# A change to a kernel

A Trainium2 kernel in raw Bass. Each change is traced through the code before it is run; then its result is given, and at the end why.

## The inputs

The reference program's inputs, by name, type and shape:

~~~text
x: float32 [2, 512, 512]
ctx_512: float32 [2, 1024, 128]
L0_xattn_Wq: float32 [2048, 512]
L0_xattn_w_kc_q: float32 [16, 128, 384]
L0_xattn_w_kc_kv: float32 [16, 128, 128]
L0_xattn_W_qr: float32 [16, 384, 64]
L0_xattn_W_kr: float32 [16, 128, 64]
L0_xattn_Wo: float32 [512, 2048]
L0_ffn_gate_w: float32 [2048, 512]
L0_ffn_gate_b: float32 [2048]
L0_ffn_val_w: float32 [2048, 512]
L0_ffn_val_b: float32 [2048]
L0_ffn_out_w: float32 [512, 2048]
L0_ffn_out_b: float32 [512]
~~~

## The kernel

This version passes the check below. Parts that the changes do not touch are left out, as marked.

~~~python
from contextlib import ExitStack
import numpy as np
import concourse.bass as bass
from concourse import mybir
ALU = mybir.AluOpType
ACT = mybir.ActivationFunctionType
AX = mybir.AxisListType.X
F32 = mybir.dt.float32
F32R = mybir.dt.float32r
BF16 = mybir.dt.bfloat16
P = 128
B, S, L = 2, 512, 1024
D = 512
H, K, DC, DQ, R = 16, 128, 128, 384, 64
HID = 2048
KD = D // P
CQ = DQ // P
U = S // P
# ... lines 19 to 24 stand in the diff
    return ("part", k, n, group)
SCORE = ("S",)
A0, A1, V1, V0, C0, C1 = ("A", 0, "next"), ("A", 1, "next"), ("V", 1, "last"), ("V", 0), ("C", 0, "next"), ("C", 1, "next")
STEPS = (
    (SCORE, part(0, 2, A0), ("T", 7, 0, "last"), part(1, 2, A0), ("T", 7, 1, "last")),
    (SCORE, ("K", 1, 0), part(0, 4, V1), ("B", 0, 0, "next"), part(1, 4, V1), ("B", 0, 1, "next"),
# ... lines 31 to 43 left out
SPLIT_KINDS = "ACKMVT"
LONG_KINDS = "ACV"
RING = 3
class Head:
    def __init__(self, number, i=None):
        self.number, self.i = number, i
    def after(self, per_head, count):
        fixed = self.number * per_head + count
        return fixed if self.i is None else self.i * (2 * per_head) + fixed
    def plus(self, n):
        return Head(self.number + n, self.i)
# ... lines 55 to 60 left out
def steps_of(first=False, last=False):
# ... lines 62 to 70 left out
def count(groups, kinds):
    return sum(g[0] in kinds for g in groups)
# ... lines 73 to 78 left out
    def __init__(self, head, kind="middle"):
        self.head, self.kind = head, kind
        self.first, self.last = kind == "first", kind == "last"
# ... lines 82 to 107 left out
        at, bank = self.order.index(group), self.bank[group]
# ... lines 109 to 112 left out
        order = [g for g, _ in self.before]
        mine = group[:-1] if self.first else group
        return order.index(mine) + 1 - len(order)
WQ, WC, WRK, WVO = range(4)
LOTS = (D, DQ, CQ * R + R, D + DC)
# ... lines 118 to 122 left out
        last = nc.vector.bn_aggr(mv[:, u, :], stats[:, u, :])
# ... lines 124 to 131 left out
def attention_setup(nc, x_in, ctx_in, cos_k, sin_k, cos_q, sin_q, t):
    with ExitStack() as ctx:
        sb = lambda name, shape, dt=F32: ctx.enter_context(nc.sbuf_tensor(name, shape, dt))
        sem = lambda name: ctx.enter_context(nc.semaphore(name))
        normed = sb("normed", [P, NU, D])
# ... lines 137 to 142 left out
        mv = sb("mv", [P, NU, 2])
        root = sb("root", [P, NU])
        var_eps = sb("var_eps", [P, NU])
        rstd = sb("rstd", [P, NU])
        tmp = sb("tmp", [P, NU])
# ... lines 148 to 151 left out
        chain, normed_ready = sem("chain"), sem("normed_ready")
# ... lines 153 to 161 left out
        with nc.Block() as block:
            @block.sync
            def _(sp):
                sp.dma_start(kv[:], ctx_in.rearrange("b (c p) d -> p (b c) d", p=P)).then_inc(kv_loaded, 16)
                sp.dma_start(tab_cos[:], cos_k).then_inc(tables, 16)
                sp.dma_start(tab_sin[:], sin_k).then_inc(tables, 16)
                sp.dma_start(t["cos"][:], cos_q).then_inc(q_tables, 16)
                sp.dma_start(t["sin"][:], sin_q).then_inc(q_tables, 16)
                sp.wait_ge(q_tables, 32)
            @block.gpsimd
            def _(pool):
# ... lines 173 to 179 left out
                half = DC // 2
# ... lines 181 to 198 left out
            def _(act):
                x_tiles = x_in.rearrange("b (u p) d -> p (b u) d", p=P)
                for q in range(4):
                    act.dma_start(t["acc"][:, 2 * q:2 * q + 2, :], x_tiles[:, 2 * q:2 * q + 2, :]).then_inc(x_loaded, 16)
                act.wait_ge(var_ready, 1)
                nc.scalar.activation(root[:], var_eps[:], ACT.Sqrt).then_inc(root_ready, 1)
                for n in range(TILES):
                    act.wait_ge(turned_full, n + 1)
                    out = x_slot(t["x_hi"], n) if n < NU else k_slot(t["kt_hi"], n - NU)
                    nc.scalar.copy(out, tile_of(turned, n)).then_inc(turned_hi, 1)
            @block.vector
            def _(dve):
                links = [0]
                def link(ins):
                    links[0] += 1
                    ins.then_inc(chain, 1)
                    dve.wait_ge(chain, links[0])
# ... lines 216 to 219 left out
                for u in range(NU):
                    nc.vector.tensor_scalar(normed[:, u, :], t["acc"][:, u, :], mv[:, u, 0:1], rstd[:, u:u + 1],
                                            ALU.subtract, ALU.mult).then_inc(normed_ready, 1)
                for n in range(TILES):
                    dve.wait_ge(turned_hi, n + 1)
                    hi, out = ((x_slot(t["x_hi"], n), x_slot(t["x_lo"], n)) if n < NU else
                               (k_slot(t["kt_hi"], n - NU), k_slot(t["kt_lo"], n - NU)))
                    nc.vector.tensor_tensor(out, tile_of(turned, n), hi.bitcast(F32), ALU.subtract).then_inc(turned_lo, 1)
            @block.tensor
            def _(pe):
                pe.wait_ge(ident_ready, 2)
                for n in range(TILES):
                    if n < NU:
                        pe.wait_ge(normed_ready, n + 1)
                    else:
                        pe.wait_ge(kv_rotated, (n - NU) // (TILES // 2 - NU // 2) + 1)
                    if n >= 6:
                        pe.wait_ge(turned_lo, n - 5)
                    for c in range(4):
                        src = (normed[:, n, c * P:(c + 1) * P] if n < NU else
# ... lines 240 to 261 stand in the diff
        pt = [sb(f"pt_{x}", [P, LC, S], F32R) for x in ("hi", "lo")]
        cv = [sb(f"cv_{x}", [P, S], F32R) for x in ("hi", "lo")]
        neg_max, sums, inv = sb("neg_max", [P, NU]), sb("sums", [P, NU]), sb("inv", [P, NU])
        scores = ps("scores", [P, 2, L])
        banks = ps("banks", [P, RING + 1, 512])
        loaded = sem("loaded")
        split_hi = sem("split_hi")
        wq_ready, wc_ready, wr_ready, wk_ready = sem("wq_ready"), sem("wc_ready"), sem("wr_ready"), sem("wk_ready")
        wv_ready, wo_ready = sem("wv_ready"), sem("wo_ready")
        rot_sum, rot_hi, rot_ready = sem("rot_sum"), sem("rot_hi"), sem("rot_ready")
# ... lines 272 to 283 stand in the diff
            if group[-1] == "next":
                return p.head.plus(1), group[:-1]
            if group[-1] == "last":
                return p.head.plus(-1), group[:-1]
            return p.head, group
        def turned_at(group):
            _, u, half = group
# ... lines 291 to 299 stand in the diff
                        sp.wait_ge(wo_ready, h.after(1, 0))
                elif lot == WC:
                    sp.wait_ge(wq_ready, h.after(1, 1))
                elif lot == WRK:
                    sp.wait_ge(wc_ready, h.after(1, 1))
                else:
                    sp.wait_ge(wk_ready, h.after(1, 1))
                src = pack[bass.ds(h.after(4, lot), 1), :, 0:LOTS[lot]].rearrange("o p n -> (o p) n")
                sp.dma_start(load[:, 0:LOTS[lot]], src).then_inc(loaded, 16)
            def prepare(p):
                for lot in (WQ, WC, WRK, WVO):
                    load_lot(p.head, lot)
# ... lines 312 to 325 stand in the diff
                if h.i is not None:
                    apart()
                nc.gpsimd.tensor_scalar(dst[0], src, 1.0, 0.0, ALU.mult, ALU.add).then_inc(split_hi, 1)
                pool.wait_ge(split_hi, h.after(6, nth + 1))
                return nc.gpsimd.tensor_tensor(dst[1], src, dst[0].bitcast(F32), ALU.subtract)
            def lot_loaded(h, lot):
                pool.wait_ge(loaded, h.after(64, 16 * (lot + 1)))
            def split_wq(h):
                lot_loaded(h, WQ)
                split(h, 0, [w[:].rearrange("p c k -> p (c k)") for w in wq], load[:, 0:D]).then_inc(wq_ready, 1)
            def split_wc(h):
                lot_loaded(h, WC)
                split(h, 1, [w[:] for w in wc], load[:, 0:DQ]).then_inc(wc_ready, 1)
# ... lines 339 to 349 left out
            def rotate(h, b, c, rot_free):
                n = 3 * b + c
                total, hi, lo = rot_cos[:, c, :], rot[0][:, c, :], rot[1][:, c, :]
                nc.gpsimd.tensor_tensor(total, total, rot_sin[:, c, :], ALU.add).then_inc(rot_sum, 1)
# ... lines 354 to 358 left out
                nc.gpsimd.tensor_scalar(hi, total, 1.0, 0.0, ALU.mult, ALU.add).then_inc(rot_hi, 1)
                pool.wait_ge(rot_hi, h.after(6, n + 1))
                nc.gpsimd.tensor_tensor(lo, total, hi.bitcast(F32), ALU.subtract).then_inc(rot_ready, 1)
            def prepare(p):
                split_wq(p.head)
                split_wc(p.head)
                split_wr_wk(p.head)
                split_wv_wo(p.head)
                for b in range(B):
                    for c in range(CQ):
                        pool.wait_ge(group_read, p.full(("B", b, max(c, 1))))
                        rotate(p.head, b, c, p.full(("C", 0)) if b else None)
# ... lines 371 to 378 stand in the diff
                    rotate(nxt, 0, c, None)
                pool.wait_ge(group_full, p.full(("K", 1, 1)))
                split_wr_wk(nxt)
                pool.wait_ge(group_full, p.full(("M",)))
                split_wv_wo(nxt)
                for c in range(CQ):
                    pool.wait_ge(group_read, p.full(("B", 1, max(c, 1), "next")))
# ... lines 386 to 394 stand in the diff
                kind, src = group[0], banks[:, p.bank[marked], :]
                if kind == "A":
                    out = q[0][:]
                elif kind == "C":
                    out = qr[:, group[1], :]
                elif kind == "K":
                    out = kr[0][:, group[1], group[2] * 512:(group[2] + 1) * 512]
                elif kind == "M":
                    out = m[0][:]
                elif kind == "V":
                    out = cv[0][:]
                else:
                    out, src = pt[0][turned_at(group)], rows3(src)
                nc.scalar.copy(out, src).then_inc(group_hi, 1)
            def exponentials(p, u):
                act.wait_ge(max_ready, p.head.after(NU, u + 1))
                if u >= 2:
                    act.wait_ge(group_full, p.full(("T", u - 2, 1)))
                elif not p.first:
                    act.wait_ge(group_full, p.read(p.earlier(("T", 6, 1))) if u == 0 else p.full(("T", 7, 1, "last")))
                nc.scalar.activation(probs[:, u % 2, :], scores[:, u % 2, :], ACT.Exp, bias=neg_max[:, u:u + 1],
                                     accum_out=sums[:, u:u + 1]).then_inc(exp_ready, 1)
            def outside(p):
                for g in p.order:
                    if g[0] in SPLIT_KINDS:
                        high_part(p, g)
            def period(p):
                for u, step in enumerate(p.steps):
                    for item in step:
                        if item == SCORE:
# ... lines 425 to 433 stand in the diff
                src = banks[:, bank, :]
                if kind in SPLIT_KINDS:
                    dve.wait_ge(group_hi, p.hi(marked))
                    if kind == "C":
                        low = qr[R:2 * R, group[1], :]
                        return nc.vector.tensor_tensor(low, banks[R:2 * R, bank, :], low.bitcast(F32), ALU.subtract)
# ... lines 440 to 447 left out
                    else:
                        pair, src = [x[turned_at(group)] for x in pt], rows3(src)
                    return nc.vector.tensor_tensor(pair[1], src, pair[0].bitcast(F32), ALU.subtract)
                if kind == "B":
                    _, b, c = group
# ... lines 453 to 456 left out
                    nc.vector.tensor_tensor(rot_cos[:, c, :], src, t["cos"][:, c, :], ALU.mult)
                    if c < 2:
                        return nc.vector.tensor_tensor(rot_sin[:, 1 - c, :], src, t["sin"][:, c, :], ALU.mult)
                    nc.vector.tensor_tensor(rot_sin[0:64, c, :], banks[64:128, bank, :], t["sin"][64:128, c, :], ALU.mult)
                    return nc.vector.tensor_tensor(rot_sin[64:128, c, :], banks[0:64, bank, :], t["sin"][0:64, c, :], ALU.mult)
                _, b, j = group
                if j == 0:
                    dve.wait_ge(exp_ready, h.after(NU, U * (b + 1)))
                    nc.vector.reciprocal(inv[:, U * b:U * (b + 1)], sums[:, U * b:U * (b + 1)]).then_inc(inv_ready, 1)
# ... lines 466 to 468 left out
                return nc.vector.scalar_tensor_tensor(out=t["acc"][:, u, :], in0=src, scalar=inv[:, u:u + 1],
                                                      in1=t["acc"][:, u, :], op0=ALU.mult, op1=ALU.add)
            def row_max(h, u):
                dve.wait_ge(scores_full, h.after(NU, u + 1))
                nc.vector.tensor_reduce(neg_max[:, u:u + 1], scores[:, u % 2, :], AX, ALU.max,
                                        negate=True).then_inc(max_ready, 1)
            def outside(p):
                for g in p.order:
                    take_out(p, g).then_inc(group_read, 1)
            def period(p):
                for u, step in enumerate(p.steps):
                    for item in step:
                        if item == SCORE:
                            row_max(p.head, u)
# ... lines 483 to 490 stand in the diff
                return mm
            def products(p, marked, k=0, parts=1):
                h, group = owner(p, marked)
                kind, out = group[0], banks[:, p.bank[marked], :]
                mark = marked[len(group):]
                free = p.bank_free(marked)
# ... lines 497 to 537 left out
                else:
                    _, u, half = group
# ... lines 540 to 542 left out
                        mm = nc.tensor.transpose(out[:, c * P:(c + 1) * P], probs[:, u % 2, at:at + P], t["ident"][:])
                if k == parts - 1:
                    mm.then_inc(group_full, 1)
            def score_tile(p, u):
# ... lines 547 to 551 left out
                else:
                    pe.wait_ge(group_read, p.read(p.earlier(("K", 0, 1, "next")), p.earlier(C0)))
# ... lines 554 to 560 left out
            def outside(p):
                for g in p.order:
                    products(p, g)
            def period(p):
                for u, step in enumerate(p.steps):
                    for item in step:
                        if item == SCORE:
                            score_tile(p, u)
                        elif item[0] == "part":
                            products(p, item[3], item[1], item[2])
# ... lines 571 to 670 stand in the diff
                    if u >= 2:
                        pe.wait_ge(xt_ready, u - 1)
                    for c in range(KD):
# ... lines 674 to 684 stand in the diff
                def link(ins):
# ... lines 686 to 744 stand in the diff
        sem = lambda name: ctx.enter_context(nc.semaphore(name))
        NH = HID // 512
        NP = 2 * NH
        HC = HID // P
        gate, val, sigma = sb("gate", [P, HID]), sb("val", [P, HID]), sb("sigma", [P, HID])
# ... lines 750 to 756 left out
        gv_full, gv_read = sem("gv_full"), sem("gv_read")
        silu_ready, hidden_ready, h_range = sem("silu_ready"), sem("hidden_ready"), sem("h_range")
        h_lifted, h_rounded = sem("h_lifted"), sem("h_rounded")
        ht_full, ht_ready, out_full, out_done, stored = sem("ht_full"), sem("ht_ready"), sem("out_full"), sem("out_done"), sem("stored")
# ... lines 761 to 763 left out
        def run(engine, tile, after):
            tile(Head(0), 0)
            tile(Head(1), 1)
            with engine.Fori(0, (NU - 2) // 2) as i:
                for odd in range(2):
                    tile(Head(2 + odd, i), 2)
            after(Head(NU - 2), Head(NU - 1))
        def acc(u):
# ... lines 772 to 776 left out
        block = ctx.enter_context(nc.Block())
        @block.tensor
        def _(pe):
# ... lines 780 to 790 left out
                    mm = nc.tensor.transpose(ps_h[:, c * P:(c + 1) * P], h_quant[:, c * P:(c + 1) * P], t["ident_b"][:])
# ... lines 792 to 804 left out
            def after(h6, h7):
                for h in (h6, h7):
                    turn(h)
                    contract(h)
            run(pe, tile, after)
        @block.vector
        def _(dve):
            def scale(h, n, before):
                dst, b, sc = ((gate, t["gate_b"], t["x_gate"]), (val, t["val_b"], t["x_val"]))[n % 2]
# ... lines 814 to 819 left out
            def range_of(h):
                one = slice(h.number % 2, h.number % 2 + 1)
# ... lines 822 to 827 left out
                nc.vector.tensor_scalar(h_out[:, one], h_gamma[:, one], t["gamma"][:, 2:3], None, ALU.mult)
                nc.vector.reciprocal(h_scale[:, one], h_gamma[:, one]).then_inc(h_range, 1)
            def round_down(h):
                dve.wait_ge(h_lifted, h.after(1, 1))
                nc.vector.tensor_scalar(h_quant[:], hidden[:, h.number % 2, :], MAGIC + 127, MAGIC, ALU.min,
                                        ALU.subtract).then_inc(h_rounded, 1)
# ... lines 834 to 837 left out
            def finish(h):
                one = slice(h.number % 2, h.number % 2 + 1)
                dve.wait_ge(out_full, h.after(1, 1))
                tile = acc(h.after(1, 0))
                nc.vector.scalar_tensor_tensor(out=tile, in0=ps_o[:], scalar=h_out[:, one],
                                               in1=tile, op0=ALU.mult, op1=ALU.add).then_inc(out_done, 1)
# ... lines 844 to 854 left out
            def after(h6, h7):
                copy_ht(h6)
                range_of(h7)
                finish(h6)
                round_down(h7)
                copy_ht(h7)
                finish(h7)
            run(dve, tile, after)
        @block.scalar
        def _(act):
            def silu(h, n, before):
                act.wait_ge(gv_read, h.after(NP, 2 * n + 1))
                nc.scalar.activation(sigma[:, part_of(n)], gate[:, part_of(n)], ACT.Silu).then_inc(silu_ready, 1)
            def lift(h):
                s = h.number % 2
                act.wait_ge(h_range, h.after(3, 3))
                nc.scalar.activation(hidden[:, s, :], hidden[:, s, :], ACT.Identity, bias=t["magic"][:],
                                     scale=h_scale[:, s:s + 1]).then_inc(h_lifted, 1)
            def tile(h, before):
                for n in range(NH):
                    silu(h, n, before)
                    if before and n == 1:
                        lift(h.plus(-1))
            run(act, tile, lambda h6, h7: lift(h7))
        @block.gpsimd
        def _(pool):
            def tile(h, before):
                for n in range(NH):
                    pool.wait_ge(silu_ready, h.after(NH, n + 1))
                    pool.wait_ge(gv_read, h.after(NP, 2 * n + 2))
                    if before == 2 and n == 0:
                        pool.wait_ge(h_rounded, h.after(1, -1))
                    nc.gpsimd.tensor_tensor(hidden[:, h.number % 2, part_of(n)], sigma[:, part_of(n)],
                                            val[:, part_of(n)], ALU.mult).then_inc(hidden_ready, 1)
            run(pool, tile, lambda h6, h7: None)
        @block.sync
        def _(sp):
            def tile(h, before):
                if before == 2:
                    store(h.plus(-2))
            def store(h):
                sp.wait_ge(out_done, h.after(1, 1))
                dst = out_tiles[bass.ds(h.after(1, 0), 1), :, :].rearrange("o p d -> (o p) d")
                sp.dma_start(dst, acc(h.after(1, 0))).then_inc(stored, 16)
            def after(h6, h7):
                store(h6)
                store(h7)
                sp.wait_ge(stored, 16 * NU)
            run(sp, tile, after)
def xattn_ffn(nc, x, ctx_in, pack, gate_w, val_w, out_w, gate_b, val_b, out_b,
              cos_q, sin_q, cos_k, sin_k, out):
# ... lines 906 to 929 stand in the diff
    f = np.arange(length, dtype=np.float32)[:, None] * inv[None, :]
    sin, cos = (np.repeat(g(f), 2, axis=-1).astype(np.float32) for g in (np.sin, np.cos))
    signed = np.concatenate([-sin[:, :dim // 2], sin[:, dim // 2:]], axis=-1)
    return cos, signed
ORDER = np.concatenate([np.arange(0, 128), np.arange(192, 320), np.arange(128, 192), np.arange(320, 384)])
def kernel(**inputs):
# ... lines 936 to 938 left out
    wq = w["L0_xattn_Wq"].reshape(H, K, KD, P).transpose(0, 3, 2, 1).reshape(H, P, D)
    wo = w["L0_xattn_Wo"].reshape(D, H, K).transpose(1, 2, 0)
    wc = w["L0_xattn_w_kc_q"][:, :, ORDER]
    wr = w["L0_xattn_W_qr"][:, ORDER, :].reshape(H, CQ, P, R).transpose(0, 2, 1, 3).reshape(H, P, CQ * R)
    wrk = np.concatenate([wr, w["L0_xattn_W_kr"]], axis=2)
    wvo = np.concatenate([wo, w["L0_xattn_w_kc_kv"]], axis=2)
    pack = np.zeros((H + 1, 4, P, max(LOTS)), np.float32)
    for lot, a in enumerate((wq, wc, wrk, wvo)):
# ... lines 947 to 969 left out
~~~

## The check

Each version is built for the chip and then run in the instruction-level simulator with its race detector on. The run must end, and the outputs must be finite and agree with the reference within bounds. A version can fail by a data race, a semaphore race, a deadlock, NaN or inf, wrong values, a read of memory that it has not written, or a refusal by the build. The simulator fills memory that was never written with NaN and refuses most reads of bytes that still belong to an earlier tile. The race detector takes semaphore waits and drains, with what follows from them, as order. Queue order serves between TensorE's matmuls and transposes, except in the row-tile case below; on another engine it does not order a compute instruction's write after an earlier compute instruction's read, whatever the distance. It also counts as data races, when nothing orders them, two engines on one PSUM bank and 32-partition quadrant, reads included; two matmuls from different row tiles of one tiling mode into one bank and quadrant; and two Pool instructions in which different Q7 cores both read or both write the same 16 partitions, the cores being counted from each operand's start partition. A wait on an engine's compute instruction covers its earlier compute instructions. Most reads of SBUF or PSUM bytes last written under another tensor's name are refused, padding included.

## Change 1, to the kernel above

~~~diff
--- before.py
+++ after.py
@@ -19,6 +19,10 @@
 NU = B * U
 LC = L // P
 NK = B * LC
+RAW_PARTS = 4
+RAW_LOTS = 3 * RAW_PARTS
+RAW_WIDTH = HID * KD // RAW_PARTS
+RAW_EARLY = 10
 EPS = 1e-5
 MAGIC = 1.5 * 2.0 ** 23
 def part(k, n, group):
@@ -240,22 +244,27 @@
                                kv_cos[:, (n - NU) * 4 + c, :])
                         mm = nc.tensor.transpose(turned[:, n % 6, c * P:(c + 1) * P], src, t["ident"][:])
                     mm.then_inc(turned_full, 1)
-def attention_heads(nc, pack, t):
+def raw_lot(sources, n):
+    src = sources[n // RAW_PARTS]
+    k = src.shape[1] // RAW_PARTS
+    return src[:, n % RAW_PARTS * k:(n % RAW_PARTS + 1) * k, :]
+def attention_heads(nc, pack, sources, t, early, raw):
     with ExitStack() as ctx:
         sb = lambda name, shape, dt=F32: ctx.enter_context(nc.sbuf_tensor(name, shape, dt))
         sem = lambda name: ctx.enter_context(nc.semaphore(name))
         ps = lambda name, shape: ctx.enter_context(nc.psum_tensor(name, shape, F32))
-        load = sb("load", [P, max(LOTS)])
-        wq = [sb(f"wq_{x}", [P, KD, K], F32R) for x in ("hi", "lo")]
-        wc = [sb(f"wc_{x}", [P, DQ], F32R) for x in ("hi", "lo")]
-        wr = [sb(f"wr_{x}", [P, CQ, 2, R], F32R) for x in ("hi", "lo")]
+        sbe = lambda name, shape, dt=F32: early.enter_context(nc.sbuf_tensor(name, shape, dt, side="right"))
+        load = sbe("load", [P, max(LOTS)])
+        wq = [sbe(f"wq_{x}", [P, KD, K], F32R) for x in ("hi", "lo")]
+        wc = [sbe(f"wc_{x}", [P, DQ], F32R) for x in ("hi", "lo")]
+        wr = [sbe(f"wr_{x}", [P, CQ, 2, R], F32R) for x in ("hi", "lo")]
         wk = [sb(f"wk_{x}", [P, 1, 2, R], F32R) for x in ("hi", "lo")]
         wv = [sb(f"wv_{x}", [P, DC], F32R) for x in ("hi", "lo")]
         wo = [sb(f"wo_{x}", [P, D], F32R) for x in ("hi", "lo")]
         m = [sb(f"m_{x}", [P, D], F32R) for x in ("hi", "lo")]
-        q = [sb(f"q_{x}", [P, S], F32R) for x in ("hi", "lo")]
-        rot_cos, rot_sin = sb("rot_cos", [P, CQ, S]), sb("rot_sin", [P, CQ, S])
-        rot = [sb(f"rot_{x}", [P, CQ, S], F32R) for x in ("hi", "lo")]
+        q = [sbe(f"q_{x}", [P, S], F32R) for x in ("hi", "lo")]
+        rot_cos, rot_sin = sbe("rot_cos", [P, CQ, S]), sbe("rot_sin", [P, CQ, S])
+        rot = [sbe(f"rot_{x}", [P, CQ, S], F32R) for x in ("hi", "lo")]
         qr = sb("qr", [P, B, S], F32R)
         kr = [sb(f"kr_{x}", [P, B, L], F32R) for x in ("hi", "lo")]
         probs = sb("probs", [P, 2, L])
@@ -272,12 +281,15 @@
         group_full, group_hi, group_read = sem("group_full"), sem("group_hi"), sem("group_read")
         scores_full, max_ready, exp_ready = sem("scores_full"), sem("max_ready"), sem("exp_ready")
         inv_ready = sem("inv_ready")
-        def run(engine, prepare, period, finish):
+        raw_loaded = [sem(f"raw_loaded{n}") for n in range(RAW_EARLY)]
+        summed = sem("summed")
+        def most_heads(engine, prepare, period, finish):
             prepare(Period(Head(0), "prepare"))
             period(Period(Head(0), "first"))
             with engine.Fori(0, (H - 2) // 2) as i:
                 for odd in range(2):
                     period(Period(Head(1 + odd, i)))
+        def last_head(engine, prepare, period, finish):
             period(Period(Head(H - 1), "last"))
             finish(Period(Head(H - 1), "finish"))
         def owner(p, group):
@@ -291,9 +303,7 @@
             return (slice(None), slice(4 * half, 4 * half + 4), slice(u % U * P, (u % U + 1) * P))
         def rows3(x):
             return x.rearrange("p (c s) -> p c s", c=4)
-        block = ctx.enter_context(nc.Block())
-        @block.sync
-        def _(sp):
+        def sync_heads(sp):
             def load_lot(h, lot):
                 if lot == WQ:
                     if h.i is not None or h.number:
@@ -312,14 +322,12 @@
                 for lot in (WQ, WC, WRK):
                     load_lot(p.head.plus(1), lot)
             def period(p):
-                if p.last:
-                    return
                 load_lot(p.head.plus(1), WVO)
                 for lot in (WQ, WC, WRK):
                     load_lot(p.head.plus(2), lot)
-            run(sp, prepare, period, lambda p: sp.wait_ge(loaded, p.head.after(64, 16 * (4 + 3))))
-        @block.gpsimd
-        def _(pool):
+            most_heads(sp, prepare, period, None)
+            sp.wait_ge(loaded, Head(H - 1).after(64, 16 * (4 + 3)))
+        def gpsimd_heads(pool):
             def apart():
                 pool.nop(nofuse=True)
             def split(h, nth, dst, src):
@@ -371,8 +379,6 @@
                 split_wq(p.head.plus(1))
                 split_wc(p.head.plus(1))
             def period(p):
-                if p.last:
-                    return
                 nxt = p.head.plus(1)
                 for c in range(CQ):
                     pool.wait_ge(group_read, p.full(("B", 0, max(c, 1), "next")))
@@ -386,9 +392,8 @@
                     rotate(nxt, 1, c, p.full(C0))
                 split_wq(p.head.plus(2))
                 split_wc(p.head.plus(2))
-            run(pool, prepare, period, lambda p: None)
-        @block.scalar
-        def _(act):
+            most_heads(pool, prepare, period, None)
+        def scalar_heads(act, run):
             def high_part(p, marked):
                 act.wait_ge(group_full, p.full(marked))
                 _, group = owner(p, marked)
@@ -425,9 +430,23 @@
                             exponentials(p, u)
                         elif done_by(item) and done_by(item)[0] in SPLIT_KINDS:
                             high_part(p, done_by(item))
-            run(act, outside, period, outside)
-        @block.vector
-        def _(dve):
+                    if p.last and u:
+                        add_up(u - 1)
+            def finish(p):
+                for g in p.order:
+                    if g[0] == "V":
+                        for n in range(U * B - 1, RAW_EARLY):
+                            add_up(n)
+                    if g[0] in SPLIT_KINDS:
+                        high_part(p, g)
+            def add_up(n):
+                act.wait_ge(raw_loaded[n], 16)
+                if n:
+                    act.wait_ge(summed, n)
+                nc.scalar.activation(t["scratch"][:], t["raw_early"][:, n, :], ACT.Abs,
+                                     accum_out=t["partial"][:, n:n + 1]).then_inc(summed, 1)
+            run(act, outside, period, finish)
+        def vector_heads(dve, run):
             def take_out(p, marked):
                 h, group = owner(p, marked)
                 bank, kind = p.bank[marked], group[0]
@@ -483,8 +502,7 @@
                         elif done_by(item):
                             take_out(p, done_by(item)).then_inc(group_read, 1)
             run(dve, outside, period, outside)
-        @block.tensor
-        def _(pe):
+        def tensor_heads(pe, run):
             def three(out, ws, xs, first=True, last=True):
                 for n, (a, c) in enumerate(((0, 0), (0, 1), (1, 0))):
                     mm = nc.tensor.matmul(out, ws[a], xs[c], start=first and n == 0, stop=last and n == 2)
@@ -571,100 +589,147 @@
                         else:
                             products(p, item)
             run(pe, outside, period, outside)
-def ffn_weights(nc, gate_w, val_w, out_w, gate_b, val_b, out_b, t):
+        with nc.Block() as block:
+            @block.sync
+            def _(sp):
+                sync_heads(sp)
+            @block.gpsimd
+            def _(pool):
+                gpsimd_heads(pool)
+            @block.scalar
+            def _(act):
+                scalar_heads(act, most_heads)
+            @block.vector
+            def _(dve):
+                vector_heads(dve, most_heads)
+            @block.tensor
+            def _(pe):
+                tensor_heads(pe, most_heads)
+        early.close()
+        t["raw_early"] = raw.enter_context(nc.sbuf_tensor("raw_early", [P, RAW_EARLY, RAW_WIDTH], F32, side="right"))
+        t["scratch"] = sb("scratch", [P, RAW_WIDTH], BF16)
+        with nc.Block() as block:
+            @block.sync
+            def _(sp):
+                for n in range(RAW_EARLY):
+                    src = raw_lot(sources, n)
+                    dst = t["raw_early"][:, n, :].rearrange("p (c n) -> p c n", c=src.shape[1])
+                    sp.dma_start(dst, src).then_inc(raw_loaded[n], 16)
+            @block.scalar
+            def _(act):
+                scalar_heads(act, last_head)
+            @block.vector
+            def _(dve):
+                vector_heads(dve, last_head)
+            @block.tensor
+            def _(pe):
+                tensor_heads(pe, last_head)
+def ffn_weights(nc, sources, gate_b, val_b, out_b, t):
     with ExitStack() as ctx:
         sb = lambda name, shape, dt=F32: ctx.enter_context(nc.sbuf_tensor(name, shape, dt))
         sem = lambda name: ctx.enter_context(nc.semaphore(name))
-        PARTS, WIDTH = 4, HID * KD // 4
-        LOTS_ALL = 3 * PARTS
-        adds = ["scalar" if n % 3 else "vector" for n in range(LOTS_ALL)]
-        rounds = [("scalar", "vector", "gpsimd", "scalar")[n % PARTS] for n in range(LOTS_ALL)]
-        raw = sb("raw", [P, LOTS_ALL, WIDTH])
-        scratch = sb("scratch", [P, 2, WIDTH], BF16)
-        partial, partial3 = sb("partial", [P, LOTS_ALL]), sb("partial3", [P, 3])
+        by_pool = (3, 7, 9)
+        by_act = [n for n in range(RAW_LOTS) if n not in by_pool]
+        late = range(RAW_EARLY, RAW_LOTS)
+        LO, HI = 0, NU // 2
+        raw_late = sb("raw_late", [P, len(late), RAW_WIDTH])
+        partial3, inv_gamma = sb("partial3", [P, 3]), sb("inv_gamma", [P, 3])
         ones, minus_magic = sb("ones", [P, P]), sb("minus_magic", [P, 1])
-        inv_gamma = sb("inv_gamma", [P, 3])
         stats, root, mv = sb("stats2", [P, NU, 6]), sb("root2", [P, NU]), sb("mv2", [P, NU, 2])
-        var_eps, tmp, rstd = sb("var_eps2", [P, NU]), sb("tmp2", [P, NU]), sb("rstd2", [P, NU])
-        normed = sb("normed2", [P, 2, D])
+        var_eps, tmp, rstd, shift = (sb(n, [P, NU]) for n in ("var_eps2", "tmp2", "rstd2", "shift"))
+        normed = sb("normed2", [P, NU, D])
         quant = sb("quant", [P, 2, D], BF16)
         x_max, x_scale = sb("x_max", [P, NU]), sb("x_scale", [P, NU])
         total = ctx.enter_context(nc.psum_tensor("total", [P, 3], F32))
         ps_x = ctx.enter_context(nc.psum_tensor("ps_x", [P, 2, 1024], BF16))
-        loaded = [sem(f"raw_loaded{n}") for n in range(LOTS_ALL)]
+        loaded = [sem(f"late_loaded{n}") for n in late]
         biases, ones_ready, total_ready, chain = sem("biases"), sem("ones_ready"), sem("total_ready"), sem("chain2")
-        summed_act, summed_dve, partial_ready = sem("summed_act"), sem("summed_dve"), sem("partial_ready")
-        gamma_ready, lifted, clipped, ternary = sem("gamma_ready"), sem("lifted"), sem("clipped"), sem("ternary_ready")
-        own_act, own_pool = sem("own_act"), sem("own_pool")
+        late_sum_act, late_sum_dve, partial_ready, gamma_ready = sem("late_sum_act"), sem("late_sum_dve"), sem("partial_ready"), sem("gamma_ready")
+        lifted, dropped, ternary = sem("lifted"), sem("dropped"), sem("ternary_ready")
+        pool_lifted, pool_clipped = sem("pool_lifted"), sem("pool_clipped")
         stats_seen, var_ready, root_ready = sem("stats_seen2"), sem("var_ready2"), sem("root_ready2")
+        shift_ready, normed_ready, scale_ready, x_lifted = sem("shift_ready"), sem("normed_ready2"), sem("scale_ready"), sem("x_lifted")
         quant_ready, xt_full, xt_ready, ident_b, biased = sem("quant_ready"), sem("xt_full"), sem("xt_ready"), sem("ident_b"), sem("biased")
-        normed_all = sem("normed_all")
-        sources = [w.rearrange("(c p) n -> p c n", p=P) for w in (gate_w, val_w, out_w)]
-        def lots(who):
-            return [n for n in range(LOTS_ALL) if rounds[n] == who]
+        def lot(n):
+            return raw_late[:, n - RAW_EARLY, :] if n in late else t["raw_early"][:, n, :]
         def ternary_lot(n):
-            return t["ternary"][:, n // PARTS, n % PARTS * WIDTH:(n % PARTS + 1) * WIDTH]
+            return t["ternary"][:, n // RAW_PARTS, n % RAW_PARTS * RAW_WIDTH:(n % RAW_PARTS + 1) * RAW_WIDTH]
         with nc.Block() as block:
             @block.sync
             def _(sp):
-                for n in range(LOTS_ALL):
-                    src = sources[n // PARTS]
-                    k = src.shape[1] // PARTS
-                    dst = raw[:, n, :].rearrange("p (c n) -> p c n", c=k)
-                    sp.dma_start(dst, src[:, n % PARTS * k:(n % PARTS + 1) * k, :]).then_inc(loaded[n], 16)
+                for k, n in enumerate(late):
+                    src = raw_lot(sources, n)
+                    sp.dma_start(lot(n).rearrange("p (c n) -> p c n", c=src.shape[1]), src).then_inc(loaded[k], 16)
                 sp.dma_start(t["out_b"][:], out_b.partition_broadcast(P)).then_inc(biases, 16)
                 sp.dma_start(t["gate_b"][:], gate_b.partition_broadcast(P)).then_inc(biases, 16)
                 sp.dma_start(t["val_b"][:], val_b.partition_broadcast(P)).then_inc(biases, 16)
             @block.gpsimd
             def _(pool):
+                nc.gpsimd.memset(ones[:], 1.0)
                 nc.gpsimd.memset(t["magic"][:], MAGIC)
-                nc.gpsimd.memset(minus_magic[:], -MAGIC)
-                nc.gpsimd.memset(ones[:], 1.0).then_inc(ones_ready, 1)
+                nc.gpsimd.memset(minus_magic[:], -MAGIC).then_inc(ones_ready, 1)
                 nc.gpsimd.tensor_copy(t["ident_b"][:], t["ident"][:]).then_inc(ident_b, 1)
+                def lift_and_clip(k, n):
+                    w = n // RAW_PARTS
+                    pool.wait_ge(gamma_ready, w + 1)
+                    nc.gpsimd.tensor_scalar(lot(n), lot(n), inv_gamma[:, w:w + 1], MAGIC, ALU.mult,
+                                            ALU.add).then_inc(pool_lifted, 1)
+                    pool.wait_ge(pool_lifted, k + 1)
+                    nc.gpsimd.tensor_scalar(lot(n), lot(n), MAGIC + 1, MAGIC - 1, ALU.min,
+                                            ALU.max).then_inc(pool_clipped, 1)
+                for k, n in enumerate(by_pool):
+                    lift_and_clip(k, n)
                 pool.wait_ge(biases, 48)
-                pool.wait_ge(normed_all, 1)
+                pool.wait_ge(normed_ready, NU)
                 for u in range(NU):
                     nc.gpsimd.tensor_tensor(t["acc"][:, u, :], t["acc"][:, u, :], t["out_b"][:], ALU.add).then_inc(biased, 1)
-                for k, n in enumerate(lots("gpsimd")):
-                    w = n // PARTS
-                    pool.wait_ge(gamma_ready, w + 1)
-                    pool.wait_ge(loaded[n], 16)
-                    lot = raw[:, n, :]
-                    nc.gpsimd.tensor_scalar(lot, lot, inv_gamma[:, w:w + 1], MAGIC, ALU.mult, ALU.add).then_inc(own_pool, 1)
-                    pool.wait_ge(own_pool, 2 * k + 1)
-                    nc.gpsimd.tensor_scalar(lot, lot, MAGIC + 1, MAGIC - 1, ALU.min, ALU.max).then_inc(own_pool, 1)
-                    pool.wait_ge(own_pool, 2 * k + 2)
-                    nc.gpsimd.tensor_scalar(ternary_lot(n), lot, -MAGIC, 1.0, ALU.add, ALU.mult).then_inc(ternary, 1)
                 pool.wait_ge(biased, NU)
             @block.scalar
             def _(act):
+                def lift(n):
+                    w = n // RAW_PARTS
+                    act.wait_ge(gamma_ready, w + 1)
+                    nc.scalar.activation(lot(n), lot(n), ACT.Identity, bias=t["magic"][:],
+                                         scale=inv_gamma[:, w:w + 1]).then_inc(lifted, 1)
+                def drop(k):
+                    act.wait_ge(pool_clipped, k + 1)
+                    nc.scalar.activation(ternary_lot(by_pool[k]), lot(by_pool[k]), ACT.Identity,
+                                         bias=minus_magic[:]).then_inc(ternary, 1)
+                def lift_tokens(first):
+                    act.wait_ge(scale_ready, 1 if first == LO else 2)
+                    for u in range(first, first + NU // 2):
+                        nc.scalar.activation(normed[:, u, :], normed[:, u, :], ACT.Identity, bias=t["magic"][:],
+                                             scale=x_scale[:, u:u + 1]).then_inc(x_lifted, 1)
+                act.wait_ge(ones_ready, 1)
+                lift(by_act[0])
                 act.wait_ge(var_ready, 1)
                 nc.scalar.activation(root[:], var_eps[:], ACT.Sqrt).then_inc(root_ready, 1)
-                mine = [n for n in range(LOTS_ALL) if adds[n] == "scalar"]
-                for k, n in enumerate(mine):
-                    act.wait_ge(loaded[n], 16)
-                    if k >= 2:
-                        act.wait_ge(summed_act, k - 1)
-                    nc.scalar.activation(scratch[:, k % 2, :], raw[:, n, :], ACT.Abs,
-                                         accum_out=partial[:, n:n + 1]).then_inc(summed_act, 1)
-                def lift(n):
-                    w = n // PARTS
-                    act.wait_ge(gamma_ready, w + 1)
-                    nc.scalar.activation(raw[:, n, :], raw[:, n, :], ACT.Identity, bias=t["magic"][:],
-                                         scale=inv_gamma[:, w:w + 1]).then_inc(lifted, 1)
-                def drop(k, n):
-                    act.wait_ge(clipped, k + 1)
-                    nc.scalar.activation(ternary_lot(n), raw[:, n, :], ACT.Identity,
-                                         bias=minus_magic[:]).then_inc(ternary, 1)
-                act.wait_ge(ones_ready, 1)
-                own = lots("scalar")
-                lift(own[0])
-                for k, n in enumerate(own):
-                    if k + 1 < len(own):
-                        lift(own[k + 1])
-                    drop(k, n)
+                lift(by_act[1])
+                act.wait_ge(shift_ready, 1)
+                for u in range(NU):
+                    nc.scalar.activation(normed[:, u, :], t["acc"][:, u, :], ACT.Identity, bias=shift[:, u:u + 1],
+                                         scale=rstd[:, u:u + 1]).then_inc(normed_ready, 1)
+                lift_tokens(LO)
+                lift_tokens(HI)
+                act.wait_ge(loaded[0], 16)
+                nc.scalar.activation(ternary_lot(late[0]), lot(late[0]), ACT.Abs,
+                                     accum_out=t["partial"][:, late[0]:late[0] + 1]).then_inc(late_sum_act, 1)
+                drop(0)
+                for n in by_act[2:6]:
+                    lift(n)
+                drop(1)
+                for n in by_act[6:]:
+                    lift(n)
+                drop(2)
             @block.tensor
             def _(pe):
+                def total_of(w):
+                    pe.wait_ge(partial_ready, w + 1)
+                    nc.tensor.matmul(total[:, w:w + 1], ones[:], partial3[:, w:w + 1], start=True,
+                                     stop=True).then_inc(total_ready, 1)
+                pe.wait_ge(ones_ready, 1)
+                total_of(0)
+                total_of(1)
                 pe.wait_ge(ident_b, 1)
                 for u in range(NU):
                     pe.wait_ge(quant_ready, u + 1)
@@ -674,11 +739,7 @@
                         mm = nc.tensor.transpose(ps_x[:, u % 2, c * P:(c + 1) * P], quant[:, u % 2, c * P:(c + 1) * P],
                                                  t["ident_b"][:])
                     mm.then_inc(xt_full, 1)
-                pe.wait_ge(ones_ready, 1)
-                for w in range(3):
-                    pe.wait_ge(partial_ready, w + 1)
-                    nc.tensor.matmul(total[:, w:w + 1], ones[:], partial3[:, w:w + 1], start=True,
-                                     stop=True).then_inc(total_ready, 1)
+                total_of(2)
             @block.vector
             def _(dve):
                 links = [0]
@@ -686,59 +747,71 @@
                     links[0] += 1
                     ins.then_inc(chain, 1)
                     dve.wait_ge(chain, links[0])
+                def add_up(w):
+                    nc.vector.tensor_reduce(partial3[:, w:w + 1], t["partial"][:, w * RAW_PARTS:(w + 1) * RAW_PARTS], AX,
+                                            ALU.add).then_inc(partial_ready, 1)
+                def mean_of(w):
+                    dve.wait_ge(total_ready, w + 1)
+                    one = slice(w, w + 1)
+                    link(nc.vector.tensor_scalar(t["gamma"][:, one], total[:, one], 1.0 / (D * HID), 1e-5, ALU.mult, ALU.max))
+                    nc.vector.reciprocal(inv_gamma[:, one], t["gamma"][:, one]).then_inc(gamma_ready, 1)
+                rounded = [0]
+                def round_down(n):
+                    rounded[0] += 1
+                    dve.wait_ge(lifted, rounded[0])
+                    nc.vector.tensor_scalar(ternary_lot(n), lot(n), MAGIC + 1, MAGIC, ALU.min,
+                                            ALU.subtract).then_inc(dropped, 1)
+                    dve.wait_ge(dropped, rounded[0])
+                    nc.vector.tensor_scalar(ternary_lot(n), ternary_lot(n), -1.0, None, ALU.max).then_inc(ternary, 1)
+                def ranges(first):
+                    for u in range(first, first + NU // 2):
+                        dve.wait_ge(normed_ready, u + 1)
+                        ins = nc.vector.tensor_reduce(x_max[:, u:u + 1], normed[:, u, :], AX, ALU.max,
+                                                      apply_absolute_value=True)
+                    link(ins)
+                    half = slice(first, first + NU // 2)
+                    link(nc.vector.tensor_scalar(t["x_gamma"][:, half], x_max[:, half], 1e-5, 1.0 / 127.0, ALU.max, ALU.mult))
+                    nc.vector.reciprocal(x_scale[:, half], t["x_gamma"][:, half]).then_inc(scale_ready, 1)
                 def copy_xt(u):
                     dve.wait_ge(xt_full, u + 1)
-                    nc.vector.tensor_copy(t["xt"][:, :, u * P:(u + 1) * P],
-                                          ps_x[:, u % 2, 0:D].rearrange("p (c s) -> p c s", c=KD)).then_inc(xt_ready, 1)
+                    nc.vector.tensor_scalar(t["xt"][:, :, u * P:(u + 1) * P],
+                                            ps_x[:, u % 2, 0:D].rearrange("p (c s) -> p c s", c=KD), -128.0, None,
+                                            ALU.max).then_inc(xt_ready, 1)
+                add_up(0)
+                add_up(1)
+                mean_of(0)
+                mean_of(1)
                 link(statistics(nc, dve, t["acc"], stats, mv, stats_seen))
                 nc.vector.tensor_scalar(var_eps[:], mv[:, :, 1], EPS, None, ALU.add).then_inc(var_ready, 1)
                 inverse_deviation(nc, dve, var_eps[:], root[:], rstd[:], tmp[:], root_ready, link)
+                link(nc.vector.tensor_tensor(tmp[:], mv[:, :, 0], rstd[:], ALU.mult))
+                nc.vector.tensor_scalar(shift[:], tmp[:], -1.0, None, ALU.mult).then_inc(shift_ready, 1)
+                round_down(by_act[0])
+                round_down(by_act[1])
+                ranges(LO)
+                ranges(HI)
+                dve.wait_ge(loaded[1], 16)
+                nc.vector.tensor_reduce(t["partial"][:, late[1]:late[1] + 1], lot(late[1]), AX, ALU.add,
+                                        apply_absolute_value=True).then_inc(late_sum_dve, 1)
                 for u in range(NU):
-                    x, one = normed[:, u % 2, :], slice(u, u + 1)
-                    link(nc.vector.tensor_scalar(x, t["acc"][:, u, :], mv[:, u, 0:1], rstd[:, one], ALU.subtract, ALU.mult))
-                    link(nc.vector.tensor_reduce(x_max[:, one], x, AX, ALU.max, apply_absolute_value=True))
-                    link(nc.vector.tensor_scalar(t["x_gamma"][:, one], x_max[:, one], 1e-5, 1.0 / 127.0, ALU.max, ALU.mult))
-                    link(nc.vector.reciprocal(x_scale[:, one], t["x_gamma"][:, one]))
-                    link(nc.vector.tensor_scalar(x, x, x_scale[:, one], MAGIC, ALU.mult, ALU.add))
-                    link(nc.vector.tensor_scalar(x, x, MAGIC + 127, MAGIC - 128, ALU.min, ALU.max))
+                    dve.wait_ge(x_lifted, u + 1)
                     if u >= 2:
                         dve.wait_ge(xt_full, u - 1)
-                    nc.vector.tensor_scalar(quant[:, u % 2, :], x, MAGIC, None, ALU.subtract).then_inc(quant_ready, 1)
+                    nc.vector.tensor_scalar(quant[:, u % 2, :], normed[:, u, :], MAGIC + 127, MAGIC, ALU.min,
+                                            ALU.subtract).then_inc(quant_ready, 1)
                     if u:
                         copy_xt(u - 1)
-                nc.vector.tensor_copy(tmp[:], rstd[:]).then_inc(normed_all, 1)
                 copy_xt(NU - 1)
-                taken = 0
-                for w in range(3):
-                    one = slice(w, w + 1)
-                    here = range(w * PARTS, (w + 1) * PARTS)
-                    for n in here:
-                        if adds[n] == "vector":
-                            dve.wait_ge(loaded[n], 16)
-                            nc.vector.tensor_reduce(partial[:, n:n + 1], raw[:, n, :], AX, ALU.add,
-                                                    apply_absolute_value=True).then_inc(summed_dve, 1)
-                    dve.wait_ge(summed_dve, adds[:(w + 1) * PARTS].count("vector"))
-                    dve.wait_ge(summed_act, adds[:(w + 1) * PARTS].count("scalar"))
-                    nc.vector.tensor_reduce(partial3[:, one], partial[:, w * PARTS:(w + 1) * PARTS], AX,
-                                            ALU.add).then_inc(partial_ready, 1)
-                    dve.wait_ge(total_ready, w + 1)
-                    link(nc.vector.tensor_scalar(t["gamma"][:, one], total[:, one], 1.0 / (D * HID), 1e-5, ALU.mult, ALU.max))
-                    nc.vector.reciprocal(inv_gamma[:, one], t["gamma"][:, one]).then_inc(gamma_ready, 1)
+                dve.wait_ge(late_sum_act, 1)
+                dve.wait_ge(late_sum_dve, 1)
+                add_up(2)
+                mean_of(2)
+                dve.wait_ge(scale_ready, 2)
                 for w, name in enumerate(("x_gate", "x_val")):
                     nc.vector.tensor_scalar(t[name][:], t["x_gamma"][:], t["gamma"][:, w:w + 1], None, ALU.mult)
-                dve.wait_ge(gamma_ready, 3)
-                clips = 0
-                for n in range(LOTS_ALL):
-                    lot, w = raw[:, n, :], n // PARTS
-                    if rounds[n] == "scalar":
-                        dve.wait_ge(lifted, clips + 1)
-                        nc.vector.tensor_scalar(lot, lot, MAGIC + 1, MAGIC - 1, ALU.min, ALU.max).then_inc(clipped, 1)
-                        clips += 1
-                    elif rounds[n] == "vector":
-                        link(nc.vector.tensor_scalar(lot, lot, inv_gamma[:, w:w + 1], MAGIC, ALU.mult, ALU.add))
-                        link(nc.vector.tensor_scalar(lot, lot, MAGIC + 1, MAGIC - 1, ALU.min, ALU.max))
-                        nc.vector.tensor_scalar(ternary_lot(n), lot, MAGIC, None, ALU.subtract).then_inc(ternary, 1)
-                dve.wait_ge(ternary, LOTS_ALL)
+                for n in by_act[2:]:
+                    round_down(n)
+                dve.wait_ge(ternary, RAW_LOTS)
 def ffn(nc, out, t):
     with ExitStack() as ctx:
         sb = lambda name, shape, dt=F32: ctx.enter_context(nc.sbuf_tensor(name, shape, dt))
@@ -906,24 +979,28 @@
     with ExitStack() as ctx:
         def sb(name, shape, dt=F32):
             return ctx.enter_context(nc.sbuf_tensor(name, shape, dt))
-        t = {"acc": sb("acc", [P, NU, D]), "ident": sb("ident", [P, P])}
-        with ExitStack() as heads:
-            def sbh(name, shape, dt=F32):
-                return heads.enter_context(nc.sbuf_tensor(name, shape, dt))
-            for x_or_k, shape in (("x", [P, KD, B * S]), ("kt", [P, B * L]), ("v", [P, NK, DC])):
-                for part in ("hi", "lo"):
-                    t[f"{x_or_k}_{part}"] = sbh(f"{x_or_k}_{part}", shape, F32R)
-            t["cos"], t["sin"] = sbh("cos", [P, CQ, S]), sbh("sin", [P, CQ, S])
+        t = {"acc": sb("acc", [P, NU, D]), "ident": sb("ident", [P, P]), "partial": sb("partial", [P, RAW_LOTS])}
+        sources = [w.rearrange("(c p) n -> p c n", p=P) for w in (gate_w, val_w, out_w)]
+        raw = ctx.enter_context(ExitStack())
+        with ExitStack() as heads, ExitStack() as early:
+            for name, shape in (("kt", [P, B * L]), ("v", [P, NK, DC])):
+                for half in ("hi", "lo"):
+                    t[f"{name}_{half}"] = heads.enter_context(nc.sbuf_tensor(f"{name}_{half}", shape, F32R))
+            for half in ("hi", "lo"):
+                t[f"x_{half}"] = early.enter_context(nc.sbuf_tensor(f"x_{half}", [P, KD, B * S], F32R, side="right"))
+            for name in ("cos", "sin"):
+                t[name] = early.enter_context(nc.sbuf_tensor(name, [P, CQ, S], F32, side="right"))
             attention_setup(nc, x, ctx_in, cos_k, sin_k, cos_q, sin_q, t)
-            attention_heads(nc, pack, t)
-        t["ternary"] = sb("ternary", [P, 3, 8192], BF16)
-        t["ident_b"] = sb("ident_b16", [P, P], BF16)
-        t["gate_b"], t["val_b"], t["out_b"] = sb("gate_bias", [P, HID]), sb("val_bias", [P, HID]), sb("out_bias", [P, D])
-        t["gamma"], t["x_gamma"] = sb("gamma", [P, 3]), sb("x_gamma", [P, NU])
-        t["x_gate"], t["x_val"] = sb("x_gate", [P, NU]), sb("x_val", [P, NU])
-        t["xt"] = sb("xt", [P, KD, B * S], BF16)
-        t["magic"] = sb("magic", [P, 1])
-        ffn_weights(nc, gate_w, val_w, out_w, gate_b, val_b, out_b, t)
+            attention_heads(nc, pack, sources, t, early, raw)
+        with raw:
+            t["ternary"] = sb("ternary", [P, 3, RAW_PARTS * RAW_WIDTH], BF16)
+            t["ident_b"] = sb("ident_b16", [P, P], BF16)
+            t["gate_b"], t["val_b"], t["out_b"] = sb("gate_bias", [P, HID]), sb("val_bias", [P, HID]), sb("out_bias", [P, D])
+            t["gamma"], t["x_gamma"] = sb("gamma", [P, 3]), sb("x_gamma", [P, NU])
+            t["x_gate"], t["x_val"] = sb("x_gate", [P, NU]), sb("x_val", [P, NU])
+            t["xt"] = sb("xt", [P, KD, B * S], BF16)
+            t["magic"] = sb("magic", [P, 1])
+            ffn_weights(nc, sources, gate_b, val_b, out_b, t)
         ffn(nc, out, t)
 def rotary_tables(length, dim):
     inv = np.float32(1.0) / np.float32(10000.0) ** (np.arange(0, dim, 2, dtype=np.float32) / np.float32(dim))
~~~

### Trace

1. Hunks in order.
- Constants: `RAW_PARTS` 4, `RAW_LOTS` 12, `RAW_WIDTH` 2048, `RAW_EARLY` 10.
- `load`, `wq`, `wc`, `wr`, `q`, `rot_*` move to an `early` stack, `side="right"`.
- New semaphores `raw_loaded0..9`, `summed`; `run` splits into `most_heads` and `last_head`.
- Sync and Pool lose `if p.last: return` and run only `most_heads`.
- ScalarE gains `add_up` (writes `scratch`, `partial`).
- Two blocks; between them `early.close()`, `raw_early` [P,10,2048] f32, `scratch` bf16.
- `ffn_weights` is rewritten: `raw_late`, `shift`, `normed2` [P,8,512], new semaphores, PSUM `total` and `ps_x`, PE order changed.
- Top level: `partial` outlives the heads; `x_hi/lo`, `cos`, `sin` move right; `ternary` keeps 3×8192.

2. Final sync wait. `Head(15).after(64, 112)` = 960+112 = 1072, the old finish value. DMAs: 7 in prepare plus 15 periods × 4 = 67, times 16 = 1072. The counts agree.

3. Space in the attention phase. The right side early holds x 32768, cos/sin 12288, load 2560, wq 4096, wc 3072, wr 3072, q 4096, rot_cos/sin 12288, rot 12288: 86528 bytes. `raw_early` needs 81920 and fits in the freed range. The left side gains 4096 (`scratch`) and 48 (`partial`), while the right shrinks by 4608, so the total stays about where it was.

4. Does the last head touch freed `early` tensors? Groups A, B, C for a head are marked "next" in the printed steps, so they belong to the preceding period; `qr`, `kr`, `wk`, `wv`, `wo`, `m` stay on the left. `steps_of(last=True)` is left out, so this is not decided here. The DMAs into `raw_early` sit in a later block than the last early access.

5. `add_up` on ScalarE. In the last period u = 1..7 gives n = 0..6; `finish` gives `range(7, 10)` at a "V" group. n=0 waits `raw_loaded0` ≥ 16; n=5 waits `summed` ≥ 5, ordering the rewrite of `scratch` after call 4; n=9 waits `summed` ≥ 9. Each DMA has its own semaphore. `partial[:, 0:10]` is written before `ffn_weights`, given one "V" group in the finish order (lines left out). Lots 10 and 11 are summed later, guarded by `late_sum_act` and `late_sum_dve` before `add_up(2)`.

6. Space in `ffn_weights`. acc 16384, ternary 49152, biases 18432, xt 8192, raw_late 16384, normed2 16384, quant 2048, ident, ident_b and ones 1280, small vectors under 1 KiB, raw_early 81920: about 211,000 bytes. The large items sum to 210176; `partial` 48, stats 192, mv 64, nine [P,8] vectors 288, five tiny ones under 50, together near 640, give about 210,820. The Trainium skill's page "SBUF — State Buffer" gives about 208 KiB usable, 212,992 bytes. The margin is near 2 KiB before padding, so the printed sizes fit.

7. PSUM `total` [P,3] f32: 12 bytes per partition, all three columns in one bank, 128 partitions, so all four quadrants. The writers and readers now read:
- PE: `total_of(0)`, `total_of(1)` back to back. The second waits only `pe.wait_ge(partial_ready, 2)`, then `nc.tensor.matmul(total[:, 1:2], ...)`.
- DVE: `add_up(0)`, `add_up(1)`, `mean_of(0)`, `mean_of(1)`. `mean_of(0)` waits `total_ready` ≥ 1 and reads `total[:, 0:1]`.

8. Is the read of column 0 ordered against the matmul into column 1? `partial_ready` reaches 2 from `add_up(1)`, which DVE issues before `mean_of(0)`. That wait therefore covers the two reduces and not the PSUM read. In the other direction, `total_ready` ≥ 1 covers only the first matmul; the wait for 2 comes in `mean_of(1)`, after the read. Between the two matmuls PE has no other wait; `ident_b` follows them and comes from Pool. In the removed code each `partial_ready` increment for w+1 came after `link(...)` on the read of `total[:, w]`, which chained the next matmul behind it; that order went with the removed loop. The Trainium skill's page "PSUM — Partial Sum Buffer" states that two engines on one bank and quadrant collide even at disjoint columns, and the check counts such a pair as a data race. The TensorE write of `total[:, 1]` and the VectorE read of `total[:, 0]` have no order either way. Both statements run once, outside any loop, on every schedule.

9. `total_of(2)` waits `partial_ready` ≥ 3 from `add_up(2)`, which DVE issues after the linked reads in `mean_of(0)` and `mean_of(1)`. That matmul is ordered, and `mean_of(2)` waits for `total_ready` ≥ 3.

10. `ps_x` [P,2,1024] bf16: 2048 bytes per slot. For u=2 PE waits `xt_ready` ≥ 1, the copy of slot 0; for u=7 it waits ≥ 6, the copy of u=5 in slot 1. `quant` for u=2 waits `xt_full` ≥ 1, for u=7 ≥ 6. Both rings close.

11. Lift and round counts. `by_act` = [0,1,2,4,5,6,8,10,11], nine lifts in the same order as nine `round_down` calls; `lifted` and `dropped` run 1..9. `ternary` gets 9 + 3 drops = 12 = `RAW_LOTS`. Lot 10: the Abs writes `ternary_lot(10)` and reads `lot(10)`; `lift(10)` waits `gamma_ready` ≥ 3, which follows `late_sum_act`. Lot 11's DVE reduce is covered the same way through `late_sum_dve`.

12. Deadlock? ScalarE: lift(0) needs gamma 1, the Sqrt needs `var_ready`, lift(1) gamma 1 again; DVE supplies both before waiting on `root_ready`. `round_down(0)`, `round_down(1)` need lifts already issued. `ranges` needs `normed_ready`, issued after `shift_ready`. `drop(0)` needs Pool's lot 3, gamma 1. Pool's lot 9 needs gamma 3, which needs the ScalarE Abs placed before `drop(0)`. No cycle appears.

13. Same-engine pairs. `lift_tokens(LO)` rewrites `normed[0:4]` after `scale_ready` ≥ 1, which follows the linked reduces that waited `normed_ready`. Pool's add onto `acc` waits `normed_ready` ≥ 8, which follows `shift_ready` and so the statistics reads. `shift` reads `tmp` behind a link; the earlier use of `tmp` in `inverse_deviation` is left out. `magic` is read on ScalarE after `ones_ready`, now attached to the third memset, covering `ones` as well.

14. Values. x: min(·, MAGIC+127) − MAGIC to bf16, clipped at −128 after the transpose; normalised magnitudes are at most 127, exact in bf16. Weights: min, subtract, then max with −1 gives −1, 0, 1; rounding of large negatives in bf16 stays below −1. Pool's min/max operands and the DVE bf16 read of PSUM are legal.

15. Weighing. Counts, space and values hold on the printed lines; steps 4 and 5 leave points open in unseen lines that come earlier in the run. The one fault shown is step 8: the matmul into `total[:, 1:2]` against the VectorE read of `total[:, 0:1]` in the same bank and quadrants, unordered regardless of schedule. The build should accept the kernel with a thin SBUF margin, and the run is expected to fail with a data race at the start of `ffn_weights`.

Verdict before the run: it fails with a data race (chance of passing: 6 in 100).

### Result

The version failed with a data race.

~~~text
PsumBankConflict: PSUM bank conflict (core 0): DVE READ(total) and the earlier PE WRITE(total) both use PSUM bank 0, partitions 0-31, and nothing orders them: the earlier instruction is PE instruction #3938 and engine DVE is only synchronized with PE instructions through #3937.
Prior Instruction I-3697 :  PE Matmult wait:S[partial_ready]>=2 out=[dt.float32@total_set+1:[[3, 128], [1, 1]]] in=[dt.float32@partial3_set+1:[[3, 128], [1, 1]], dt.float32@ones_set:[[128, 128], [1, 128]]] start_tensor_calc=True stop_tensor_calc=True tile_size=(128, 128) tile_position=(0, 0)  update:S[total_ready]++1
Current Instruction I-3752 : DVE TensorScalarPtr wait:S[total_ready]>=1 out=[dt.float32@gamma_set:[[3, 128], [1, 1]]] in=[dt.float32@total_set:[[3, 128], [1, 1]], 0.00000095367431640625, 0.00001] op0=AluOpType.mult reverse0=False op1=AluOpType.max reverse1=False apply_transpose=False is_tensor_scalar_addr=False is_scalar_tensor_tensor=False is_tensor_tensor_scan=False negate_second_output=False  update:S[chain2]++1
~~~

## Trying a fix

Step 8 found this: I-3697, PE #3938, is the matmul released by `partial_ready` at 2; I-3752 is `mean_of(0)`, whose `total_ready` wait of 1 reaches only #3937. The first read of `total` has to wait for both back-to-back matmuls.

~~~diff
--- before.py
+++ after.py
@@ -752,5 +752,5 @@
                                             ALU.add).then_inc(partial_ready, 1)
                 def mean_of(w):
-                    dve.wait_ge(total_ready, w + 1)
+                    dve.wait_ge(total_ready, max(w + 1, 2))
                     one = slice(w, w + 1)
                     link(nc.vector.tensor_scalar(t["gamma"][:, one], total[:, one], 1.0 / (D * HID), 1e-5, ALU.mult, ALU.max))
~~~

With the wait at 2, both matmuls precede either early read. Neither needs more from VectorE than `add_up(0)` and `add_up(1)`, already issued, so no cycle arises. The third matmul still follows the linked reads through `partial_ready` at 3, and `mean_of(2)` still waits for 3. No space or count changes. The remaining risk is a later fault, in the rest of `ffn_weights` or in `ffn`, that the first one hid; the printed waits there appear closed. Chance of passing: 88 in 100.

The patched version passed the check.

The patched version passed, which confirms that the missing order between the two accesses to the shared bank was what stopped the check. It does not test a chip, since it was not run there. The waits become 2, 2 and 3, so both early reads follow both matmuls: this cures the fault. It gives up the overlap of `mean_of(0)` with `total_of(1)`. Holding `total_of(1)` back on TensorE until that read is done would also serve, but was not tried.

## Why change 1 failed

The rule that decides the case is stated in the Trainium skill's page "PSUM — Partial Sum Buffer": two engines on one bank and quadrant collide even at disjoint columns. Before the change, the reduce that let the next matmul go followed the linked read of the preceding column.

A chip is exposed too: by that page, an overlap in time raises `PSUM_COLLISION` (status 1004) and can give the reader wrong data, here in `gamma`. Whether these two short instructions overlap on a chip was not run.

The trace in hindsight. Step 8 decided it and named the pair that the message reports. Step 6 miscounts: "nine [P,8] vectors 288" should be ten (`root2`, `var_eps2`, `tmp2`, `rstd2`, `shift`, `x_max`, `x_scale`, `x_gamma`, `x_gate`, `x_val`), 320 bytes. The total becomes 210,844; the build accepted it. Steps 4, 5 and the `tmp` remark in 13 rested on left-out lines; the patched version changes only the wait in `mean_of` and passed, which settles them for the simulator.

To carry over. When two engines access one PSUM bank and 32-partition quadrant, check that each such pair of accesses is ordered one way or the other, reads included and whatever the columns. A wait for the matmul that wrote the column being read does not cover a later matmul into that bank and quadrant.
